# A change to a kernel

A Trainium2 kernel in raw Bass. Each change is traced through the code before it is run; then its result is given, and at the end why.

## The inputs

From the reference program:

~~~python
kernel_name = 'mk_macaron_d2_jaxref_r8_13ceb9'
~~~

The reference program's inputs, by name, type and shape:

~~~text
L0_attn_x: float32 [8, 256, 128]
L0_attn_w_qkv: float32 [384, 128]
L0_attn_b_qkv: float32 [384]
L0_attn_w_lepe: float32 [128, 1, 3]
L0_attn_b_lepe: float32 [128]
L0_ffn_router_w: float32 [64, 128]
L0_ffn_w_gate: float32 [64, 128, 96]
L0_ffn_w_up: float32 [64, 128, 96]
L0_ffn_w_down: float32 [64, 96, 128]
L0_ffn_ws_gate_up: float32 [128, 192]
L0_ffn_ws_down: float32 [96, 128]
L1_attn_Wq: float32 [128, 1024]
L1_attn_bq: float32 [1024]
L1_attn_Wk: float32 [128, 1024]
L1_attn_Wv: float32 [128, 1024]
L1_attn_Wproj: float32 [1024, 128]
L1_attn_bproj: float32 [128]
L1_attn_Wr: float32 [128, 160]
L1_attn_br: float32 [160]
L1_attn_b_nd: float32 [10, 128]
L1_ffn_Wg: float32 [128, 8]
L1_ffn_bg: float32 [8]
L1_ffn_W1: float32 [8, 128, 512]
L1_ffn_b1: float32 [8, 512]
L1_ffn_W2: float32 [8, 512, 128]
L1_ffn_b2: float32 [8, 128]
~~~

## The kernel

This version passes the check below. Parts that the changes do not touch are left out, as marked.

~~~python
from contextlib import ExitStack
import numpy as np
import concourse.bass as bass
from concourse import mybir
F32 = mybir.dt.float32
BF16 = mybir.dt.bfloat16
I32 = mybir.dt.int32
F32R = mybir.dt.float32r
ALU = mybir.AluOpType
ACT = mybir.ActivationFunctionType
AX = mybir.AxisListType
ds = bass.ds
P = 128
BATCH = 8
SEQ = 256
TOKENS = BATCH * SEQ
TILES = TOKENS // P
BLOCK = 512
EPS = 1e-5
E0, TOP0, F0, CAPACITY = 64, 8, 96, 64
E1, F1 = 8, 512
FC1 = F1 // P
class Chain:
    def __init__(self, sem, start=0):
        self.sem, self.n = sem, start
    def on(self, ins):
        self.n += 1
        ins.then_inc(self.sem, 1)
        return self.n
class Core:
    def __init__(self, nc, ctx):
        self.nc, self.ctx = nc, ctx
        self.stage_sems = []
        self.indirect_sems = [ctx.enter_context(nc.semaphore(f"indirect{i}")) for i in range(8)]
        self.indirect_counts = [0] * 8
    def sem(self, name):
        s = self.ctx.enter_context(self.nc.semaphore(name))
        self.stage_sems.append(s)
        return s
    def indirect(self, totals):
        own = [(self.indirect_sems[i], self.indirect_counts[i]) for i in range(len(totals))]
        for i, n in enumerate(totals):
            self.indirect_counts[i] += n
        return own
def wait_sent(eng, sent, n):
    sem, before = sent
    eng.wait_ge(sem, before + n)
def bcast(ap, n):
    return ap.unsqueeze(len(ap.shape)).to_broadcast(list(ap.shape) + [n])
def constants(core):
    nc, ctx = core.nc, core.ctx
    core.x = ctx.enter_context(nc.sbuf_tensor("x", [P, TILES, P], F32))
    core.ident = ctx.enter_context(nc.sbuf_tensor("ident", [P, P], F32))
    core.identb = ctx.enter_context(nc.sbuf_tensor("identb", [P, P], BF16))
    core.tri = ctx.enter_context(nc.sbuf_tensor("tri", [P, P], BF16))
    core.ones = ctx.enter_context(nc.sbuf_tensor("ones", [P, P], BF16))
    core.psum = ctx.enter_context(nc.psum_tensor("psum", [P, 8, 512], F32))
    core.bank = [core.psum[:, i, :] for i in range(8)]
    core.const_filled = core.sem("const_filled")
    core.const_ready = core.sem("const_ready")
    def pool(eng):
        eng.memset(core.ident[:, :], 0.0).then_inc(core.const_filled, 1)
        eng.memset(core.identb[:, :], 0.0).then_inc(core.const_filled, 1)
        eng.memset(core.tri[:, :], 1.0).then_inc(core.const_filled, 1)
        eng.memset(core.ones[:, :], 1.0).then_inc(core.const_ready, 1)
        eng.wait_ge(core.const_filled, 3)
        for m in (core.ident, core.identb):
            eng.affine_select(out=m[:, :], in_=m[:, :], compare_op=ALU.not_equal, fill=1.0,
                              base=0, pattern=[[-1, P]], channel_multiplier=1).then_inc(core.const_ready, 1)
        eng.affine_select(out=core.tri[:, :], in_=core.tri[:, :], compare_op=ALU.is_ge, fill=0.0,
                          base=0, pattern=[[1, P]], channel_multiplier=-1).then_inc(core.const_ready, 1)
    return pool
class LayerNorm:
    def __init__(self, core, ctx, name, xn=None):
        nc = core.nc
        self.core = core
        sb = lambda n, s, d=F32: ctx.enter_context(nc.sbuf_tensor(f"{name}_{n}", s, d))
        self.xn = sb("xn", [P, TILES, P]) if xn is None else xn
        self.xnT = sb("xnT", [P, TOKENS])
# ... lines 80 to 92 left out
    def vector(self, dve):
        c = Chain(self.chain)
        def step(ins):
            dve.wait_ge(c.sem, c.on(ins))
# ... lines 97 to 107 left out
        step(dve.tensor_tensor(t, rstd, rstd, ALU.mult))
        step(dve.tensor_tensor(t, t, ve, ALU.mult))
        step(dve.tensor_scalar(t, t, -0.5, 1.5, ALU.mult, ALU.add))
        step(dve.tensor_tensor(rstd, rstd, t, ALU.mult))
        for t in range(TILES):
            dve.tensor_scalar(self.xn[:, t, :], x[:, t, :], self.mean_var[:, t, 0:1], self.rstd[:, t:t + 1],
                              ALU.subtract, ALU.mult).then_inc(self.xn_ready, 1)
    def tensor(self, pe):
        for t in range(TILES):
            pe.wait_ge(self.xn_ready, t + 1)
            last = pe.transpose(self.ps[t // 4][:, P * (t % 4):P * (t % 4) + P], self.xn[:, t, :],
                                self.core.ident[:, :])
            if t % 4 == 3:
                last.then_inc(self.turned, 1)
    def scalar(self, act):
        act.wait_ge(self.var_ready, 1)
        act.activation(self.std[:, :], self.ve[:, :], ACT.Sqrt).then_inc(self.std_ready, 1)
        for q in range(4):
            act.wait_ge(self.turned, q + 1)
            act.activation(self.xnT[:, 512 * q:512 * q + 512], self.ps[q][:, :], ACT.Copy).then_inc(self.xnT_ready, 1)
# ... lines 128 to 133 left out
    pe.matmul(out, lhs[1], rhs[0], start=start, stop=False)
    pe.matmul(out, lhs[0], rhs[1], start=False, stop=False)
    return pe.matmul(out, lhs[0], rhs[0], start=False, stop=stop)
def mixture_one(core, name, ctx, w):
    nc = core.nc
# ... lines 139 to 151 stand in the diff
    rows = sb("rows", [P, K, TILES, ROW])
    ln = LayerNorm(core, ctx, name, xn=rows[:, 0, :, 0:P])
    empty = sb("empty", [P, ROW])
    wg = sb("wg", [P, E1])
    bg = sb("bg", [P, E1])
    logit = sb("logit", [P, TILES, 2 * E1])
    top = sb("top", [P, TILES, 8])
    repl = sb("repl", [P, TILES, 2 * E1])
    taken = sb("taken", [P, TILES, E1])
    sel = sb("sel", [P, TILES, E1], BF16)
# ... lines 162 to 177 stand in the diff
    lowp = sb("lowp", [P, TILES])
    slot = sb("slot", [P, K, TILES], I32)
    most = sb("most", [P, TILES])
    ex = sb("ex", [P, TILES, E1])
    total = sb("total", [P, TILES])
# ... lines 183 to 196 stand in the diff
    ps_logit = bank[7].rearrange("p (a n) -> p a n", a=4)
    ps_rank = bank[4][:, 0:P]
    ps_count = bank[5][:, 0:E1]
    sem = lambda n: core.sem(f"{name}_{n}")
    loaded = sem("loaded")
# ... lines 202 to 204 left out
    lower_ready = sem("lower_ready")
# ... lines 206 to 210 left out
    sel_ready = sem("sel_ready")
    chosen_ready = sem("chosen_ready")
    ranked = sem("ranked")
    counted = sem("counted")
    experts_ready = sem("experts_ready")
# ... lines 216 to 223 stand in the diff
    h_done = sem("h_done")
    relu_done = sem("relu_done")
    y_done = sem("y_done")
    y_ready = sem("y_ready")
    back_loaded = [sem(f"back_loaded{i}") for i in range(4)]
    def sync(sp):
        sp.dma_start(wg[:, :], w["Wg"]).then_inc(loaded, 16)
        sp.dma_start(bg[:, :], w["bg"].unsqueeze(0).to_broadcast([P, E1])).then_inc(loaded, 16)
        sp.wait_ge(empty_filled, 2)
# ... lines 233 to 259 stand in the diff
    def gpsimd(pool):
        pool.memset(empty[:, 0:P], 0.0).then_inc(empty_filled, 1)
        pool.iota(empty[:, P:ROW].bitcast(I32), [[0, ROW - P]], base=NOWHERE, channel_multiplier=0).then_inc(empty_filled, 1)
        pool.iota(rows[:, :, :, P:P + 1].rearrange("p k t n -> p k (t n)").bitcast(I32), [[1, K], [K, TILES]], base=0,
                  channel_multiplier=K * TILES).then_inc(numbered, 1)
# ... lines 265 to 273 stand in the diff
                           base=0, pattern=[[1, E1], [-1, E1]], channel_multiplier=0).then_inc(lower_ready, 1)
        pool.wait_ge(emptied, 16)
        pool.wait_ge(numbered, 2)
        pool.wait_ge(rows_doubled, 1)
        pool.wait_ge(slots_ready, 2)
        for k in range(K):
# ... lines 280 to 293 stand in the diff
        for q in range(4):
            pe.wait_ge(ln.xnT_ready, q + 1)
            for i in range(4 * q, 4 * q + 4):
                last = pe.matmul(ps_logit[:, i // 4, E1 * (i % 4):E1 * (i % 4) + E1], ln.xnT[:, P * i:P * i + P],
                                 wg[:, :], start=True, stop=True)
# ... lines 299 to 304 stand in the diff
                             stop=(d == TILES - 1), skip_group_check=True)
# ... lines 306 to 334 stand in the diff
            if i + 1 < PASSES:
                turn(i + 1)
            hidden(i)
            if i >= 1:
                down(i - 1)
        down(PASSES - 1)
    def scalar(act):
        ln.scalar(act)
        act.wait_ge(ln.xn_ready, TILES)
# ... lines 344 to 357 stand in the diff
        def step(ins):
            dve.wait_ge(c_.sem, c_.on(ins))
        def over_tiles(ap):
            return ap.unsqueeze(1).to_broadcast([P, TILES, E1])
        dve.wait_ge(logits_done, 1)
        dve.wait_ge(absent_filled, 1)
        step(dve.tensor_tensor(logit[:, :, 0:E1].rearrange("p (a b) e -> p a b e", b=4),
                               ps_logit[:, :, 0:4 * E1].rearrange("p a (b e) -> p a b e", b=4),
                               bg[:, :].unsqueeze(1).unsqueeze(1).to_broadcast([P, 4, 4, E1]), ALU.add))
# ... lines 367 to 370 left out
        step(dve.memset(top[:, :, K:8], ABSENT))
        for t in range(TILES):
            last = dve.match_replace(repl[:, t, :], top[:, t, :], logit[:, t, :], TAKEN)
        step(last)
        dve.tensor_scalar(sel[:, :, :], repl[:, :, 0:E1], 1.0e38, None, ALU.is_gt).then_inc(sel_ready, 1)
        step(dve.tensor_scalar(taken[:, :, :], repl[:, :, 0:E1], 1.0e38, None, ALU.is_gt))
        step(dve.tensor_reduce(chosen_f[:, :], taken[:, :, :].rearrange("p t e -> p e t"), AX.X, ALU.add))
# ... lines 378 to 387 stand in the diff
        step(dve.tensor_scalar(offset[:, :], first_tile[:, :], float(SLOTS), None, ALU.mult))
        dve.wait_ge(ranked, 1)
        step(dve.tensor_tensor(place[:, :, :], ps_rank.rearrange("p (t e) -> p t e", e=E1), over_tiles(offset[:, :]),
                               ALU.add))
        step(dve.tensor_tensor(place[:, :, :], place[:, :, :], taken[:, :, :], ALU.mult))
        dve.tensor_reduce(both[:, :], place[:, :, :], AX.X, ALU.add)
        step(dve.tensor_reduce(high[:, :], place[:, :, :], AX.X, ALU.max))
        dve.tensor_scalar(slot[:, 1, :], high[:, :], -1.0, None, ALU.add).then_inc(slots_ready, 1)
        step(dve.tensor_tensor(lowp[:, :], both[:, :], high[:, :], ALU.subtract))
# ... lines 397 to 405 stand in the diff
        step(dve.tensor_reduce(den[:, :], ex[:, :, :], AX.X, ALU.add))
# ... lines 407 to 436 stand in the diff
                for t in range(4 * q, 4 * q + 4):
                    last = dve.scalar_tensor_tensor(core.x[:, t, :], back[:, t, k, :], weight[:, k, t:t + 1],
                                                    core.x[:, t, :], ALU.mult, ALU.add)
                step(last)
    return dict(sync=sync, gpsimd=gpsimd, tensor=tensor, scalar=scalar, vector=vector)
def mixture_zero(core, name, ctx, w):
    nc = core.nc
    sb = lambda n, s, d=F32: ctx.enter_context(nc.sbuf_tensor(f"{name}_{n}", s, d))
    ln = LayerNorm(core, ctx, name)
    bank = core.bank
# ... lines 447 to 449 left out
    WSLOTS = 10
    QUADS = E0 // WE
    CE = BLOCK // CAPACITY
# ... lines 453 to 461 left out
    ex = sb("ex", [P, TILES, E0])
# ... lines 463 to 465 left out
    base = sb("base", [P, TILES, E0])
# ... lines 467 to 471 left out
    count = sb("count", [1, 1], I32)
    zeros = sb("zeros", [P, BLOCK], BF16)
# ... lines 474 to 477 left out
    S = sb("S", [P, RING, BLOCK], BF16)
# ... lines 479 to 481 left out
    act_s = sb("act_s", [F0, 2, BLOCK])
    hT = sb("hT", [F0, 2, BLOCK])
# ... lines 484 to 489 left out
    ST = sb("ST", [P, RING, BLOCK])
    summed = sb("summed", [P, P])
    sem = lambda n: core.sem(f"{name}_{n}")
# ... lines 493 to 501 left out
    weights_ready = sem("weights_ready")
# ... lines 503 to 514 left out
    w_loaded = [sem(f"w_loaded{i}") for i in range(WSLOTS)]
# ... lines 516 to 520 left out
    y_done = sem("y_done")
# ... lines 522 to 540 left out
    def sync(sp):
# ... lines 542 to 544 left out
        sp.dma_start(number[:, :], w["slot_number"].unsqueeze(0).to_broadcast([P, CAPACITY])).then_inc(loaded, 16)
        for q in range(QUADS):
            s = q % WSLOTS
            if q >= WSLOTS:
                sp.wait_ge(y_done, q - WSLOTS + 1)
            sp.dma_start(wgu[s][:, :, :], w["gate_up"][:, WE * q:WE * q + WE, :]).then_inc(w_loaded[s], 16)
            sp.dma_start(wd[s][:, :, :], w["down"][:, WE * q:WE * q + WE, :]).then_inc(w_loaded[s], 16)
    def gpsimd(pool):
        pool.memset(zeros[:, :], 0.0).then_inc(filled, 1)
        pool.memset(place[:, TILES, :], 0.0).then_inc(filled, 1)
        for i, (value, rest, parts) in enumerate(three_parts):
            for k, (full, out) in enumerate(((value, rest), (rest, parts[2]))):
                pool.wait_ge(rounded, 2 * i + (k + 1))
                pool.tensor_tensor(out, full, parts[k], ALU.subtract).then_inc(cut, 1)
# ... lines 559 to 562 left out
    def tensor(pe):
# ... lines 564 to 571 left out
        def shared(q):
            gate, up = bank[2 * (q % 2)], bank[2 * (q % 2) + 1]
            xq = ln.xnT[:, BLOCK * q:BLOCK * q + BLOCK]
            if q >= 2:
                pe.wait_ge(sh_added, q - 1)
            pe.matmul(gate[0:F0, :], wsgu[:, 0:F0], xq, start=True, stop=True)
            pe.matmul(up[0:F0, :], wsgu[:, F0:2 * F0], xq, start=True, stop=True).then_inc(sh_gu, 1)
        def shared_out(q):
            pe.wait_ge(sh_h, q + 1)
            for t in range(4):
                last = pe.matmul(bank[2 * (q % 2)][:, P * t:P * t + P], hT[:, q % 2, P * t:P * t + P], wsd[:, :],
# ... lines 583 to 590 left out
        for h in range(2):
            m = mask[:, 8 * h:8 * h + 8, :].rearrange("p t e -> p (t e)")
            pe.matmul(bank[4 + h], core.tri[:, :], m, start=True, stop=True)
            last = pe.matmul(bank[6 + h], core.ones[:, :], m, start=True, stop=True)
# ... lines 595 to 602 left out
        n = pe.value_load(count[0:1, 0:1], min_val=1, max_val=TILES)
# ... lines 604 to 606 left out
        for half in range(2):
# ... lines 608 to 612 left out
            with pe.Fori(0, n) as t:
                for k in range(HALF):
                    pe.wait_ge(s_made[half], t * HALF + (k + 1))
                    for i in range(3):
                        pe.matmul(bank[k], xpart[:, i, ds(t, 1), :].rearrange("p t n -> p (t n)"), S[:, k, :],
                                  start=False, stop=False, skip_group_check=True)
                    for j in range(WP):
                        p = (half * HALF + k) * WP + j
                        rhs = wpart[:, ds(t, 1), 2 * p:2 * p + 2, :].rearrange("p t e i -> p (t e i)")
# ... lines 622 to 628 left out
        def gate_up(q):
            s = q % WSLOTS
            pe.wait_ge(w_loaded[s], 32 * (q // WSLOTS + 1))
# ... lines 632 to 639 left out
        def turn_hidden(q):
# ... lines 641 to 643 left out
            for j in range(2):
                last = pe.transpose(turned_bank(q)[:, P * j:P * j + P], hidden[:, q % 2, j, :], core.ident[:, :])
            last.then_inc(h_turned, 1)
        def down(q):
# ... lines 648 to 657 left out
            last.then_inc(y_done, 1)
# ... lines 659 to 696 left out
    def scalar(act):
        def copy(out, in_):
            return act.activation(out, in_, ACT.Copy)
# ... lines 700 to 703 left out
        act.activation(ex[:, :, :], ex[:, :, :], ACT.Exp).then_inc(exp_done, 1)
# ... lines 705 to 709 left out
        for q in range(4):
# ... lines 711 to 714 left out
            if q == 1:
                round_part(0, 1)
                act.wait_ge(weights_ready, 1)
# ... lines 718 to 721 left out
        n = act.value_load(count[0:1, 0:1], min_val=1, max_val=TILES)
        for k in range(2 * HALF):
            act.wait_ge(gathered, k + 1)
            act.activation(XT[:, BLOCK * k:BLOCK * k + BLOCK], bank[k % HALF], ACT.Copy).then_inc(xt_ready, 1)
# ... lines 726 to 738 left out
        with act.Fori(0, n) as t:
            for k in range(CHUNKS):
                act.wait_ge(c_turned, t * CHUNKS + (k + RING + 1))
                act.wait_ge(combined, t * CHUNKS + (k + 1))
                copy(ST[:, k % RING, :].bitcast(F32R), bank[k % RING].bitcast(BF16)[:, 0:BLOCK]).then_inc(st_ready, 1)
    def vector(dve):
        ln.vector(dve)
        c = Chain(chain)
        def step(ins):
            dve.wait_ge(c.sem, c.on(ins))
        def shared_hidden(q):
# ... lines 750 to 752 left out
            dve.tensor_tensor(hT[:, q % 2, :], act_s[:, q % 2, :], bank[2 * (q % 2) + 1][0:F0, :],
                              ALU.mult).then_inc(sh_h, 1)
        def shared_add(q):
            dve.wait_ge(sh_y, q + 1)
            xq = core.x[:, 4 * q:4 * q + 4, :]
            dve.scalar_tensor_tensor(xq, bank[2 * (q % 2)].rearrange("p (t n) -> p t n", n=P), 0.5, xq,
                                     ALU.mult, ALU.add).then_inc(sh_added, 1)
        most, den = (col[:, i, :] for i in range(2))
        dve.wait_ge(logits_done, 1)
        for h in range(2):
            lg = bank[4 + h].rearrange("p (t e) -> p t e", e=E0)
            step(dve.tensor_reduce(most[:, 8 * h:8 * h + 8], lg, AX.X, ALU.max))
            step(dve.tensor_tensor(ex[:, 8 * h:8 * h + 8, :], lg, bcast(most[:, 8 * h:8 * h + 8], E0), ALU.subtract))
        dve.sem_inc(shifted, 1)
        dve.wait_ge(exp_done, 1)
        for i in range(TILES):
            last = dve.max(top[:, i, :], ex[:, i, :])
        step(last)
        shared_hidden(0)
        for i in range(TILES):
            last = dve.match_replace(repl[:, i, :], top[:, i, :], ex[:, i, :], -1.0)
# ... lines 774 to 778 left out
        step(dve.scalar_tensor_tensor(weight[:, :, :], repl[:, :, :], 0.0, ex[:, :, :], ALU.is_lt, ALU.mult))
        step(dve.tensor_reduce(den, top[:, :, :], AX.X, ALU.add))
        step(dve.reciprocal(den, den))
        step(dve.tensor_scalar(den, den, 0.5, None, ALU.mult))
        step(dve.tensor_tensor(weight[:, :, :], weight[:, :, :], bcast(den, E0), ALU.mult))
        dve.sem_inc(weights_ready, 1)
# ... lines 785 to 787 left out
        step(dve.memset(base[:, 0, :], 0.0))
        for i in range(TILES - 1):
            tot = bank[6 + i // 8][:, E0 * (i % 8):E0 * (i % 8) + E0]
            step(dve.tensor_tensor(base[:, i + 1, :], base[:, i, :], tot, ALU.add))
        step(dve.tensor_reduce(room[:, 0, :], base[0:1, :, :], AX.X, ALU.min))
        step(dve.tensor_scalar(room[:, 1, :], room[:, 0, :], float(CAPACITY), None, ALU.is_lt))
        step(dve.tensor_reduce(count_f[:, :], room[:, 1, :], AX.X, ALU.add))
# ... lines 795 to 797 left out
        for h in range(2):
            cum = bank[4 + h].rearrange("p (t e) -> p t e", e=E0)
            bh = base[:, 8 * h:8 * h + 8, :]
            step(dve.tensor_tensor(bh, bh, cum, ALU.add))
        step(dve.scalar_tensor_tensor(base[:, :, :], base[:, :, :], float(CAPACITY), base[:, :, :], ALU.is_le, ALU.mult))
        step(dve.tensor_tensor(place[:, 0:TILES, :], base[:, :, :], mask[:, :, :], ALU.mult))
# ... lines 804 to 806 left out
        n = dve.value_load(count[0:1, 0:1], min_val=1, max_val=TILES)
        def make_chunk(t, k, slot):
            return dve.tensor_tensor(S[:, slot, :].rearrange("p (t e n) -> p t e n", t=1, n=CAPACITY),
                                     bcast(place[:, ds(t, 1), CE * k:CE * k + CE], CAPACITY),
                                     number[:, :].unsqueeze(1).unsqueeze(1).to_broadcast([P, 1, CE, CAPACITY]),
                                     ALU.is_equal)
# ... lines 813 to 820 left out
        step(dve.tensor_reduce(wboth[:, :, :], bank[4][:, 0:6 * PAIRS].rearrange("p (q e i) -> p q e i", e=2, i=3),
                               AX.X, ALU.add))
# ... lines 823 to 827 left out
        def take_hidden(q):
# ... lines 829 to 831 left out
            dve.tensor_tensor(hidden[:, q % 2, :, :], gate[:, q % 2, :, :], gate_up_bank(q)[:, :, F0:2 * F0],
                              ALU.mult).then_inc(h_ready, 1)
        def take_turned(q):
            dve.wait_ge(h_turned, q + 1)
            if q >= 2:
                dve.wait_ge(y_done, q - 1)
            dve.tensor_copy(hiddenT[:, q % 2, :], turned_bank(q)).then_inc(hT_ready, 1)
        def take_outputs(g):
            dve.wait_ge(y_done, 2 * g + 2)
# ... lines 841 to 843 left out
            dve.tensor_tensor(ys_group(g), y_bank(g).rearrange("p (q n) -> p q n", n=P), bcast(wslot[:, p], P),
                              ALU.mult).then_inc(ys_ready, 1)
# ... lines 846 to 856 left out
        with dve.Fori(0, n) as t:
# ... lines 858 to 862 left out
            dve.tensor_reduce(summed[:, :], bank[6][:, 0:2 * P].rearrange("p (i n) -> p n i", i=2), AX.X,
                              ALU.add).then_inc(sum_read, 1)
            dve.wait_ge(sum_read, t + 2)
            xt = core.x[:, ds(t, 1), :].rearrange("p t n -> p (t n)")
# ... lines 867 to 872 left out
def attention_zero(core, name, ctx, w):
    nc = core.nc
    sb = lambda n, s, d=F32: ctx.enter_context(nc.sbuf_tensor(f"{name}_{n}", s, d))
    ln = LayerNorm(core, ctx, name)
    bank = core.bank
    SCALE = float(1.0 / np.sqrt(D0))
# ... lines 879 to 892 left out
    vT = sb("vT", [P, BLOCK])
    lT = sb("lT", [P, TOKENS])
# ... lines 895 to 941 left out
    def sync(sp):
        sp.dma_start(wqkv[:, :, :], w["w_qkv"]).then_inc(loaded, 16)
        sp.dma_start(bqkv[:, :, :], w["b_qkv"].unsqueeze(0).to_broadcast([P, 3, P])).then_inc(loaded, 16)
# ... lines 945 to 949 left out
    def gpsimd(pool):
# ... lines 951 to 959 left out
        pool.affine_select(out=select[:, :, :], in_=select[:, :, :], compare_op=ALU.not_equal, fill=1.0, base=0,
                           pattern=[[-1, H0], [0, P]], channel_multiplier=1).then_inc(filled, 1)
        pool.wait_ge(filled, 8)
        pool.affine_select(out=select[:, :, :], in_=select[:, :, :], compare_op=ALU.not_equal, fill=1.0, base=-H0,
                           pattern=[[-1, H0], [0, P]], channel_multiplier=1).then_inc(consts, 1)
# ... lines 965 to 980 left out
    def stack_batch(copy, b):
        s = b % 2
        t = slice(2 * b, 2 * b + 2)
        for a, copies in enumerate((
# ... lines 985 to 987 left out
            for i, slots in copies:
# ... lines 989 to 991 left out
                last = copy(dst, src.unsqueeze(2).to_broadcast([P, 2 * H0, n, D0]))
# ... lines 993 to 1002 left out
    def tensor(pe):
# ... lines 1004 to 1042 left out
        def turn_out(b, s, g, following=False):
# ... lines 1044 to 1049 left out
            for qt in range(2):
                last = pe.transpose(bank[7][:, P * qt:P * qt + P], OT[:, g % 2, P * qt:P * qt + P], core.ident[:, :])
            last.then_inc(o_turned, 1)
        def turn_convolution(b, s):
            pe.wait_ge(o_added, b * 4 + 1)
            pe.wait_ge(v_staged, b + 1)
            for qt in range(2):
                last = pe.transpose(bank[7][:, P * qt:P * qt + P], lTs[s][:, P * qt:P * qt + P], core.ident[:, :])
# ... lines 1058 to 1092 left out
        for q in range(4):
# ... lines 1094 to 1104 left out
            pe.matmul(bank[7], wqkv[:, 2, :], ln.xnT[:, BLOCK * q:BLOCK * q + BLOCK],
# ... lines 1106 to 1131 left out
    def scalar(act):
        def copy(out, in_):
            return act.activation(out, in_, ACT.Copy)
# ... lines 1135 to 1151 left out
        for q in range(4):
# ... lines 1153 to 1158 left out
            act.activation(part[0][:, :, 4 * q:4 * q + 4, :], z[:, :, :, :], ACT.Copy).then_inc(rounded, 1)
            act.wait_ge(rest_ready, 2 * q + 1)
            act.activation(part[1][:, :, 4 * q:4 * q + 4, :], rest[:, :, :, :], ACT.Copy).then_inc(rounded, 1)
# ... lines 1162 to 1173 left out
    def vector(dve):
        ln.vector(dve)
        c = Chain(chain)
        def step(ins):
            dve.wait_ge(c.sem, c.on(ins))
        dve.wait_ge(loaded, 7 * 16)
        for q in range(4):
# ... lines 1181 to 1183 left out
            for i in range(2):
                step(dve.tensor_tensor(z[:, i, :, :], bank[4 + i].rearrange("p (t n) -> p t n", n=P),
                                       bqkv[:, i, :].unsqueeze(1).to_broadcast([P, 4, P]), ALU.add))
            dve.tensor_scalar(e[:, :, :, :], z[:, :, :, :], 0.0, None, ALU.min).then_inc(neg_ready, 1)
            step(dve.tensor_tensor(V[:, 4 * q:4 * q + 4, :], bank[6].rearrange("p (t n) -> p t n", n=P),
                                   bqkv[:, 2, :].unsqueeze(1).to_broadcast([P, 4, P]), ALU.add))
# ... lines 1190 to 1192 left out
            lq = lT[:, BLOCK * q:BLOCK * q + BLOCK]
# ... lines 1194 to 1242 left out
        def finish_group(b, s, g):
# ... lines 1244 to 1247 left out
            dve.tensor_tensor(attn[:, :, :, :], o[:, :, :, 0:D0], bcast(rden[:, :, :], D0), ALU.mult).then_inc(o_scaled, 1)
# ... lines 1249 to 1284 left out
RH = 8
ZW = 3 * SPAN
MASKED = 1e9
def attention_one(core, name, ctx, w):
    nc = core.nc
    sb = lambda n, s, d=F32: ctx.enter_context(nc.sbuf_tensor(f"{name}_{n}", s, d))
    ln = LayerNorm(core, ctx, name)
    bank = core.bank
    RSCALE = float(D1) ** -0.5
    GH = RH // 2
# ... lines 1295 to 1314 left out
    SLOTS = 4
# ... lines 1316 to 1324 left out
    flat = X1[0][:, :, :].rearrange("p h n -> p (h n)")
# ... lines 1326 to 1343 left out
    x_turned = [[core.sem(f"{name}_x_turned{i}{c}") for c in range(2)] for i in range(2)]
# ... lines 1345 to 1368 left out
        which, j = kind
# ... lines 1370 to 1372 left out
    def sync(sp):
# ... lines 1374 to 1378 left out
        sp.dma_start(bp_row[:, :], w["bproj"].unsqueeze(0).to_broadcast([P, P])).then_inc(loaded, 16)
# ... lines 1380 to 1387 left out
        for s in range(2):
            for q in range(2):
                rows = z[s][q].ap().rearrange("(p h n) -> p h n", h=H1, n=ZW)
                for side in ((2 * SPAN,), (0, 2 * SPAN))[q]:
                    sp.dma_start(rows[:, :, side:side + SPAN],
                                 pad[:, :].unsqueeze(1).to_broadcast([P, H1, SPAN])).then_inc(pads_written, 16)
        for b in range(BATCH):
            s = b % 2
            for c in range(2):
# ... lines 1397 to 1408 left out
                for q in range(2):
                    turned = bass.AP(z[s][q], RH * c * ZW + 2 * SPAN - 1 - SPAN * q,
                                     [[H1 * ZW - 1, P], [ZW, RH], [1, SPAN * (q + 1)]])
                    sp.dma_start((X0, X1)[q][s][:, heads, :], turned).then_inc(x_turned[s][c], 16)
    def gpsimd(pool):
# ... lines 1414 to 1420 left out
        def split(b):
            if b >= 2:
                pool.wait_ge(piece_done, (b - 1) * PIECES)
            full, high, rest = ln.xnT[:, SEQ * b:SEQ * b + SEQ], xs[0][:, b % 2, :], xs[1][:, b % 2, :]
            high_part(pool.tensor_copy, high, full).then_inc(xs_high, 1)
            pool.wait_ge(xs_high, b + 1)
            rest_part(pool, rest, full, high).then_inc(xs_ready, 1)
# ... lines 1428 to 1435 left out
    def normalise(eng, b, h):
# ... lines 1437 to 1440 left out
        eng.tensor_scalar(pr[:, o, P:3 * P], pr[:, o, P:3 * P], rinv[:, o, 1:2], None, ALU.mult).then_inc(pn_ready, 1)
# ... lines 1442 to 1553 left out
    def store_piece(eng, is_act, b, kind):
        which, j = kind
# ... lines 1556 to 1564 left out
        elif which == "G":
# ... lines 1566 to 1568 left out
            first = RH * c + GH * half
# ... lines 1570 to 1584 left out
    def scalar(act):
# ... lines 1586 to 1588 left out
        for raw, parts in cuts:
            high_part(lambda out, in_: act.activation(out, in_, ACT.Copy), parts[0], raw).then_inc(w_high, 1)
        act.wait_ge(prep, 2)
        def probabilities(n):
            o = n % SLOTS
            act.wait_ge(l_ready, n + 1)
            if n >= SLOTS:
                act.wait_ge(p_turned, n - SLOTS + 1)
# ... lines 1597 to 1600 left out
        def take_turned(n):
# ... lines 1602 to 1604 left out
            act.activation(PT[:, n % TSLOTS, :], bank[2 + n % 2][:, 0:3 * P], ACT.Copy).then_inc(pT_ready, 1)
        def take_values(m):
# ... lines 1607 to 1610 left out
            act.activation(AT[:, c, :], bank[4 + 3 * (c % 2)][:, 0:SEQ], ACT.Copy).then_inc(aT_ready, 1)
# ... lines 1612 to 1625 left out
    def vector(dve):
        ln.vector(dve)
        dve.wait_ge(loaded, LOADS * 16)
        dve.tensor_scalar(bq[:, 1, :], bq[:, 0, :], -RSCALE, None, ALU.mult).then_inc(prep, 1)
# ... lines 1630 to 1633 left out
        dve.tensor_tensor(core.x[:, :, :], core.x[:, :, :],
                          bp_row[:, :].unsqueeze(1).to_broadcast([P, TILES, P]), ALU.add).then_inc(prep, 1)
        dve.wait_ge(prep, 2)
        def logits(b, h):
# ... lines 1638 to 1640 left out
            if n >= SLOTS:
                dve.wait_ge(p_ready, n - SLOTS + 1)
            if h % RH == 0:
                dve.wait_ge(x_turned[s][h // RH], 32 * (b // 2 + 1))
# ... lines 1645 to 1649 left out
        def invert(b, h):
            n = b * H1 + h
            dve.wait_ge(p_ready, n + 1)
            if POOL_NORMALISES and n >= SLOTS:
                dve.wait_ge(pn_ready, n - SLOTS + 1)
            dve.reciprocal(rinv[:, n % SLOTS, :], sums[:, n % SLOTS, :]).then_inc(inv_ready, 1)
# ... lines 1656 to 1677 left out
        core = Core(nc, ctx)
# ... lines 1679 to 1737 left out
    step = np.exp(np.arange(0, D0, 2, dtype=np.float32) * np.float32(-np.log(10000.0) / D0))
# ... lines 1739 to 1774 left out
~~~

## The check

Each version is built for the chip and then run in the instruction-level simulator with its race detector on. The run must end, and the outputs must be finite and agree with the reference within bounds. A version can fail by a data race, a semaphore race, a deadlock, NaN or inf, wrong values, a read of memory that it has not written, or a refusal by the build. The simulator fills memory that was never written with NaN and refuses most reads of bytes that still belong to an earlier tile.

## Change 1, to the kernel above

~~~diff
--- before.py
+++ after.py
@@ -139,13 +139,14 @@
     sb = lambda n, s, d=F32: ctx.enter_context(nc.sbuf_tensor(f"{name}_{n}", s, d))
     bank = core.bank
     K = 2
-    SLOTS = 256
-    HALVES = SLOTS // P
+    SLOTS = P
     PASSES = K * TOKENS // SLOTS + E1 - 1
     ROW = 132
-    WBUF = 6
-    YBUF = 4
-    GROUPS = ((0, 1), (1, 4), (4, 12), (12, PASSES))
+    YBUF = 6
+    WBUF = 3
+    GROUPS = ((0, 2), (2, 8), (8, 22), (22, PASSES))
+    LAST = 4
+    WARM = 18
     ABSENT = -3.0e38
     TAKEN = 3.0e38
     NOWHERE = 1 << 20
@@ -162,16 +163,21 @@
     chosen = sb("chosen", [P, E1], BF16)
     chosen_f = sb("chosen_f", [P, E1])
     lower = sb("lower", [P, E1, E1])
-    fill = sb("fill", [P, E1])
+    FULL = TOKENS // SLOTS
+    fill = sb("fill", [P, FULL])
+    full = sb("full", [P, E1, FULL])
     cmp = sb("cmp", [P, E1, E1])
     tiles_of = sb("tiles_of", [P, E1])
     first_tile = sb("first_tile", [P, E1])
     end_tile = sb("end_tile", [P, E1])
     offset = sb("offset", [P, E1])
-    tile_number = sb("tile_number", [1, PASSES])
-    tile_cmp = sb("tile_cmp", [1, PASSES, E1])
-    tile_sum = sb("tile_sum", [1, PASSES])
+    tile_number = sb("tile_number", [P, PASSES])
+    expert_number = sb("expert_number", [P, E1])
+    tile_cmp = sb("tile_cmp", [P, PASSES, E1])
+    tile_pick = sb("tile_pick", [P, PASSES, E1])
+    tile_sum = sb("tile_sum", [P, PASSES])
     tile_expert = sb("tile_expert", [1, PASSES], I32)
+    tile_bias = sb("tile_bias", [P, FC1, PASSES])
     place = sb("place", [P, TILES, E1])
     both = sb("both", [P, TILES])
     high = sb("high", [P, TILES])
@@ -183,14 +189,15 @@
     den = sb("den", [P, TILES])
     part = sb("part", [P, TILES, E1])
     weight = sb("weight", [P, K, TILES])
-    w1 = [sb(f"w1_{i}", [P, F1]) for i in range(WBUF)]
-    w2 = [sb(f"w2_{i}", [P, FC1, P]) for i in range(WBUF)]
-    b1 = [sb(f"b1_{i}", [P, FC1]) for i in range(WBUF)]
-    b2 = [sb(f"b2_{i}", [P, P]) for i in range(WBUF)]
-    xin = sb("xin", [P, PASSES * HALVES, ROW])
+    w12 = sb("w12", [P, E1, 2 * F1])
+    wt = [sb(f"wt{i}", [P, 2 * F1]) for i in range(WBUF)]
+    b1 = sb("b1", [P, E1, FC1])
+    b2 = sb("b2", [E1, P])
+    exT = sb("exT", [E1, TOKENS])
+    xin = sb("xin", [P, PASSES, ROW])
     xT = sb("xT", [P, 2, SLOTS])
     hT = sb("hT", [P, 2, FC1, SLOTS])
-    y = [sb(f"y{i}", [P, HALVES, P]) for i in range(YBUF)]
+    y = [sb(f"y{i}", [P, P]) for i in range(YBUF)]
     back = sb("back", [P, TILES, K, P])
     slots_dram = nc.dram_tensor(f"{name}_slots_dram", [PASSES * SLOTS, ROW], F32)
     back_dram = nc.dram_tensor(f"{name}_back_dram", [K * TOKENS, P], F32)
@@ -216,8 +223,15 @@
     slots_ready = sem("slots_ready")
     shifted = sem("shifted")
     exp_done = sem("exp_done")
-    rows_sent, *y_sent = core.indirect([16 * K * TILES] + [16 * HALVES * len(range(s, PASSES, YBUF)) for s in range(YBUF)])
-    w_loaded = [sem(f"w_loaded{i}") for i in range(WBUF)]
+    rows_sent, last_sent, *y_sent = core.indirect([16 * (K * TILES - LAST), 16 * LAST] + [16 * len(range(s, PASSES, YBUF)) for s in range(YBUF)])
+    w_loaded = sem("w_loaded")
+    weights_ready = sem("weights_ready")
+    copied = sem("copied")
+    ex_turned = sem("ex_turned")
+    exT_ready = sem("exT_ready")
+    b2_done = sem("b2_done")
+    b2_added = sem("b2_added")
+    bias_ready = sem("bias_ready")
     x_loaded = [sem(f"x_loaded{i}") for i in range(len(GROUPS))]
     x_turned = sem("x_turned")
     xT_ready = sem("xT_ready")
@@ -233,27 +247,19 @@
         per = PASSES * SLOTS // P
         sp.dma_start(slots_dram[:, :].rearrange("(p r) n -> p r n", p=P),
                      empty[:, :].unsqueeze(1).to_broadcast([P, per, ROW])).then_inc(emptied, 16)
-        sp.wait_ge(experts_ready, 1)
-        def weights(i):
-            s = i % WBUF
-            if i >= WBUF:
-                sp.wait_ge(y_ready, i - WBUF + 1)
-                sp.wait_ge(relu_done, FC1 * (i - WBUF + 1))
-            e = sp.value_load(tile_expert[0:1, i:i + 1], min_val=0, max_val=E1 - 1)
-            sp.dma_start(w1[s][:, :], w["W1"][ds(e, 1)].rearrange("a d f -> d (a f)")).then_inc(w_loaded[s], 16)
-            sp.dma_start(b1[s][:, :], w["b1"][:, ds(e, 1), :].rearrange("p a c -> p (a c)")).then_inc(w_loaded[s], 16)
-            sp.dma_start(w2[s][:, :, :], w["W2"][ds(e, 1)].rearrange("a (c p) d -> p (a c) d", p=P)).then_inc(w_loaded[s], 16)
-            sp.dma_start(b2[s][:, :], w["b2"][ds(e, 1), :].to_broadcast([P, P])).then_inc(w_loaded[s], 16)
-        for i in range(WBUF):
-            weights(i)
-        wait_sent(sp, rows_sent, 16 * K * TILES)
+        sp.dma_start(b1[:, :, :], w["b1"]).then_inc(w_loaded, 16)
+        sp.dma_start(b2[:, :], w["b2"]).then_inc(w_loaded, 16)
+        for e in range(E1):
+            sp.dma_start(w12[:, e, 0:F1], w["W1"][e]).then_inc(w_loaded, 16)
+            sp.dma_start(w12[:, e, F1:2 * F1].rearrange("p (c d) -> p c d", d=P),
+                         w["W2"][e].rearrange("(c p) d -> p c d", p=P)).then_inc(w_loaded, 16)
+        wait_sent(sp, rows_sent, 16 * (K * TILES - LAST))
+        wait_sent(sp, last_sent, 16 * LAST)
         for g, (first, end) in enumerate(GROUPS):
-            sp.dma_start(xin[:, HALVES * first:HALVES * end, :], slots_dram[SLOTS * first:SLOTS * end, :]
+            sp.dma_start(xin[:, first:end, :], slots_dram[SLOTS * first:SLOTS * end, :]
                          .rearrange("(a p) n -> p a n", p=P)).then_inc(x_loaded[g], 16)
-        for i in range(WBUF, PASSES):
-            weights(i)
         for s in range(YBUF):
-            wait_sent(sp, y_sent[s], 16 * HALVES * len(range(s, PASSES, YBUF)))
+            wait_sent(sp, y_sent[s], 16 * len(range(s, PASSES, YBUF)))
         rows_back = back_dram[:, :].rearrange("(p t k) d -> p t k d", p=P, k=K)
         for q in range(4):
             sp.dma_start(back[:, 4 * q:4 * q + 4, :, :], rows_back[:, 4 * q:4 * q + 4, :, :]).then_inc(back_loaded[q], 16)
@@ -265,9 +271,11 @@
         pool.memset(rows[:, :, :, P + 1:ROW], 0.0).then_inc(numbered, 1)
         pool.memset(logit[:, :, E1:2 * E1], ABSENT).then_inc(absent_filled, 1)
         pool.memset(lower[:, :, :], 1.0).then_inc(lower_filled, 1)
-        pool.iota(fill[:, :], [[SLOTS, E1]], base=0, channel_multiplier=0,
+        pool.iota(fill[:, :], [[SLOTS, FULL]], base=0, channel_multiplier=0,
                   allow_small_or_imprecise_dtypes=True).then_inc(lower_ready, 1)
         pool.iota(tile_number[:, :], [[1, PASSES]], base=0, channel_multiplier=0,
+                  allow_small_or_imprecise_dtypes=True).then_inc(lower_ready, 1)
+        pool.iota(expert_number[:, :], [[1, E1]], base=0, channel_multiplier=0,
                   allow_small_or_imprecise_dtypes=True).then_inc(lower_ready, 1)
         pool.wait_ge(lower_filled, 1)
         pool.affine_select(out=lower[:, :, :], in_=lower[:, :, :], compare_op=ALU.is_gt, fill=0.0,
@@ -280,14 +288,14 @@
             for t in range(TILES):
                 pool.indirect_dma_start(slots_dram[:, :], bass.IndirectOffsetOnAxis(ap=slot[:, k, t:t + 1], axis=0),
                                         rows[:, k, t, :], None, bounds_check=PASSES * SLOTS - 1,
-                                        oob_is_err=False).then_inc(rows_sent[0], 16)
+                                        oob_is_err=False).then_inc(
+                                            (rows_sent if k * TILES + t < K * TILES - LAST else last_sent)[0], 16)
         for i in range(PASSES):
             pool.wait_ge(y_ready, i + 1)
-            for a in range(HALVES):
-                pool.indirect_dma_start(back_dram[:, :],
-                                        bass.IndirectOffsetOnAxis(ap=xin[:, HALVES * i + a, P:P + 1].bitcast(I32), axis=0),
-                                        y[i % YBUF][:, a, :], None, bounds_check=K * TOKENS - 1,
-                                        oob_is_err=False).then_inc(y_sent[i % YBUF][0], 16)
+            pool.indirect_dma_start(back_dram[:, :],
+                                    bass.IndirectOffsetOnAxis(ap=xin[:, i, P:P + 1].bitcast(I32), axis=0),
+                                    y[i % YBUF][:, :], None, bounds_check=K * TOKENS - 1,
+                                    oob_is_err=False).then_inc(y_sent[i % YBUF][0], 16)
     def tensor(pe):
         ln.tensor(pe)
         pe.wait_ge(loaded, 32)
@@ -299,6 +307,7 @@
         last.then_inc(logits_done, 1)
         pe.wait_ge(sel_ready, 1)
         flat = sel[:, :, :].rearrange("p t e -> p (t e)")
+        sel_flat = flat.unsqueeze(1).to_broadcast([P, 4, P])
         pe.matmul(ps_rank, core.tri[:, :], flat, start=True, stop=False, skip_group_check=True)
         for d in range(1, TILES):
             last = pe.matmul(ps_rank[:, E1 * d:P], core.ones[:, :], flat[:, 0:E1 * (TILES - d)], start=False,
@@ -306,29 +315,45 @@
         last.then_inc(ranked, 1)
         pe.wait_ge(chosen_ready, 1)
         pe.matmul(ps_count, core.ones[:, :], chosen[:, :], start=True, stop=True).then_inc(counted, 1)
+        pe.wait_ge(weights_ready, 1)
+        for t in range(TILES):
+            last = pe.transpose(bank[t // 4][0:E1, P * (t % 4):P * (t % 4) + P], ex[:, t, :], core.ident[:, :])
+            if t % 4 == 3:
+                last.then_inc(ex_turned, 1)
+        pe.wait_ge(w_loaded, 16 * (2 + 2 * E1))
+        for q in range(4):
+            pe.wait_ge(exT_ready, q + 1)
+            for t in range(4 * q, 4 * q + 4):
+                last = pe.matmul(bank[q][:, P * (t % 4):P * (t % 4) + P], exT[:, P * t:P * t + P], b2[:, :], start=True,
+                                 stop=True)
+            last.then_inc(b2_done, 1)
+        wait_sent(pe, rows_sent, 16 * (K * TILES - LAST))
+        for i in range(WARM):
+            pe.matmul(bank[4], core.ones[:, :], sel_flat, start=True, stop=True)
         def turn(i):
             pe.wait_ge(x_loaded[next(g for g, (_, end) in enumerate(GROUPS) if i < end)], 16)
             if i >= 2:
                 pe.wait_ge(xT_ready, i - 1)
-            for a in range(HALVES):
-                last = pe.transpose(bank[6 + i % 2][:, P * a:P * a + P], xin[:, HALVES * i + a, 0:P], core.ident[:, :])
-            last.then_inc(x_turned, 1)
+            pe.transpose(bank[6 + i % 2][:, 0:P], xin[:, i, 0:P], core.ident[:, :]).then_inc(x_turned, 1)
         def hidden(i):
-            pe.wait_ge(w_loaded[i % WBUF], 64 * (i // WBUF + 1))
             pe.wait_ge(xT_ready, i + 1)
+            pe.wait_ge(copied, i + 1)
+            if i < 2:
+                pe.wait_ge(b2_added, i + 1)
+            else:
+                pe.wait_ge(relu_done, FC1 * (i - 1))
             for c in range(FC1):
-                if i >= 2:
-                    pe.wait_ge(relu_done, FC1 * (i - 2) + (c // 2 * 2 + 2))
-                pe.matmul(bank[2 * (i % 2) + c // 2][:, SLOTS * (c % 2):SLOTS * (c % 2) + SLOTS],
-                          w1[i % WBUF][:, P * c:P * c + P], xT[:, i % 2, :], start=True, stop=True).then_inc(h_done, 1)
+                last = pe.matmul(bank[i % 2][:, P * c:P * c + P], wt[i % WBUF][:, P * c:P * c + P], xT[:, i % 2, :],
+                                 start=True, stop=True)
+            last.then_inc(h_done, 1)
         def down(i):
             if i >= 2:
                 pe.wait_ge(y_ready, i - 1)
-            pe.wait_ge(relu_done, FC1 * (i + 1))
-            for a in range(HALVES):
-                for c in range(FC1):
-                    last = pe.matmul(bank[4 + i % 2][:, P * a:P * a + P], hT[:, i % 2, c, P * a:P * a + P],
-                                     w2[i % WBUF][:, c, :], start=(c == 0), stop=(c == FC1 - 1))
+            for c in range(FC1):
+                pe.wait_ge(relu_done, FC1 * i + c + 1)
+                last = pe.matmul(bank[4 + i % 2][:, 0:P], hT[:, i % 2, c, :],
+                                 wt[i % WBUF][:, F1 + P * c:F1 + P * c + P],
+                                 start=(c == 0), stop=(c == FC1 - 1))
             last.then_inc(y_done, 1)
         turn(0)
         for i in range(PASSES):
@@ -344,14 +369,17 @@
         act.activation(rows[:, 1, :, 0:P], rows[:, 0, :, 0:P], ACT.Copy).then_inc(rows_doubled, 1)
         act.wait_ge(shifted, 1)
         act.activation(ex[:, :, :], ex[:, :, :], ACT.Exp).then_inc(exp_done, 1)
+        for q in range(4):
+            act.wait_ge(ex_turned, q + 1)
+            act.activation(exT[:, BLOCK * q:BLOCK * q + BLOCK], bank[q][0:E1, :], ACT.Copy).then_inc(exT_ready, 1)
+        act.wait_ge(bias_ready, 1)
         for i in range(PASSES):
-            act.wait_ge(w_loaded[i % WBUF], 64 * (i // WBUF + 1))
             if i >= 2:
                 act.wait_ge(y_done, i - 1)
+            act.wait_ge(h_done, i + 1)
             for c in range(FC1):
-                act.wait_ge(h_done, FC1 * i + (c // 2 * 2 + 2))
-                act.activation(hT[:, i % 2, c, :], bank[2 * (i % 2) + c // 2][:, SLOTS * (c % 2):SLOTS * (c % 2) + SLOTS],
-                               ACT.Relu, bias=b1[i % WBUF][:, c:c + 1]).then_inc(relu_done, 1)
+                act.activation(hT[:, i % 2, c, :], bank[i % 2][:, P * c:P * c + P], ACT.Relu,
+                               bias=tile_bias[:, c, i:i + 1]).then_inc(relu_done, 1)
     def vector(dve):
         ln.vector(dve)
         c_ = Chain(chain)
@@ -378,10 +406,10 @@
         dve.tensor_copy(chosen[:, :], chosen_f[:, :]).then_inc(chosen_ready, 1)
         dve.tensor_tensor(ex[:, :, :], logit[:, :, 0:E1], bcast(most[:, :], E1), ALU.subtract).then_inc(shifted, 1)
         dve.wait_ge(counted, 1)
-        dve.wait_ge(lower_ready, 3)
-        step(dve.tensor_tensor(cmp[:, :, :], bcast(ps_count, E1), fill[:, :].unsqueeze(1).to_broadcast([P, E1, E1]),
-                               ALU.is_gt))
-        step(dve.tensor_reduce(tiles_of[:, :], cmp[:, :, :], AX.X, ALU.add))
+        dve.wait_ge(lower_ready, 4)
+        step(dve.tensor_tensor(full[:, :, :], bcast(ps_count, FULL),
+                               fill[:, :].unsqueeze(1).to_broadcast([P, E1, FULL]), ALU.is_gt))
+        step(dve.tensor_reduce(tiles_of[:, :], full[:, :, :], AX.X, ALU.add))
         step(dve.tensor_tensor(cmp[:, :, :], lower[:, :, :], tiles_of[:, :].unsqueeze(1).to_broadcast([P, E1, E1]),
                                ALU.mult))
         step(dve.tensor_reduce(first_tile[:, :], cmp[:, :, :], AX.X, ALU.add))
@@ -397,9 +425,10 @@
         dve.tensor_scalar(slot[:, 0, :], lowp[:, :], -1.0, None, ALU.add).then_inc(slots_ready, 1)
         step(dve.tensor_tensor(end_tile[:, :], first_tile[:, :], tiles_of[:, :], ALU.add))
         step(dve.tensor_tensor(tile_cmp[:, :, :], bcast(tile_number[:, :], E1),
-                               end_tile[0:1, :].unsqueeze(1).to_broadcast([1, PASSES, E1]), ALU.is_ge))
+                               end_tile[:, :].unsqueeze(1).to_broadcast([P, PASSES, E1]), ALU.is_ge))
         step(dve.tensor_reduce(tile_sum[:, :], tile_cmp[:, :, :], AX.X, ALU.add))
-        dve.tensor_scalar(tile_expert[:, :], tile_sum[:, :], float(E1 - 1), None, ALU.min).then_inc(experts_ready, 1)
+        step(dve.tensor_scalar(tile_sum[:, :], tile_sum[:, :], float(E1 - 1), None, ALU.min))
+        dve.tensor_copy(tile_expert[:, :], tile_sum[0:1, :]).then_inc(experts_ready, 1)
         dve.wait_ge(exp_done, 1)
         step(dve.tensor_reduce(total[:, :], ex[:, :, :], AX.X, ALU.add))
         step(dve.tensor_tensor(ex[:, :, :], ex[:, :, :], taken[:, :, :], ALU.mult))
@@ -407,30 +436,54 @@
         step(dve.scalar_tensor_tensor(den[:, :], total[:, :], 1e-9, den[:, :], ALU.mult, ALU.add))
         step(dve.reciprocal(den[:, :], den[:, :]))
         step(dve.tensor_scalar(den[:, :], den[:, :], 0.5, None, ALU.mult))
-        step(dve.tensor_tensor(ex[:, :, :], ex[:, :, :], bcast(den[:, :], E1), ALU.mult))
+        dve.tensor_tensor(ex[:, :, :], ex[:, :, :], bcast(den[:, :], E1), ALU.mult).then_inc(weights_ready, 1)
+        dve.wait_ge(weights_ready, 1)
         for k, where in ((1, high), (0, lowp)):
             step(dve.tensor_tensor(part[:, :, :], place[:, :, :], bcast(where[:, :], E1), ALU.is_equal))
             step(dve.tensor_tensor(part[:, :, :], part[:, :, :], ex[:, :, :], ALU.mult))
             step(dve.tensor_reduce(weight[:, k, :], part[:, :, :], AX.X, ALU.add))
+        step(dve.tensor_tensor(tile_cmp[:, :, :], bcast(tile_sum[:, :], E1),
+                               expert_number[:, :].unsqueeze(1).to_broadcast([P, PASSES, E1]), ALU.is_equal))
+        dve.wait_ge(w_loaded, 16 * (2 + 2 * E1))
+        for c in range(FC1):
+            step(dve.tensor_tensor(tile_pick[:, :, :], tile_cmp[:, :, :],
+                                   b1[:, :, c].unsqueeze(1).to_broadcast([P, PASSES, E1]), ALU.mult))
+            ins = dve.tensor_reduce(tile_bias[:, c, :], tile_pick[:, :, :], AX.X, ALU.add)
+            if c < FC1 - 1:
+                step(ins)
+        ins.then_inc(bias_ready, 1)
+        for q in range(4):
+            dve.wait_ge(b2_done, q + 1)
+            xq = core.x[:, 4 * q:4 * q + 4, :]
+            dve.tensor_tensor(xq, xq, bank[q].rearrange("p (t d) -> p t d", d=P), ALU.add).then_inc(b2_added, 1)
+        dve.wait_ge(experts_ready, 1)
+        expert = [dve.value_load(tile_expert[0:1, i:i + 1], min_val=0, max_val=E1 - 1) for i in range(PASSES)]
         def xT_out(i):
             dve.wait_ge(x_turned, i + 1)
             if i >= 2:
-                dve.wait_ge(h_done, FC1 * (i - 1))
+                dve.wait_ge(h_done, i - 1)
             dve.tensor_copy(xT[:, i % 2, :], bank[6 + i % 2][:, 0:SLOTS]).then_inc(xT_ready, 1)
         def y_out(i):
             dve.wait_ge(y_done, i + 1)
-            dve.wait_ge(w_loaded[i % WBUF], 64 * (i // WBUF + 1))
             if i >= YBUF:
-                wait_sent(dve, y_sent[i % YBUF], 16 * HALVES * (i // YBUF))
-            dve.tensor_tensor(y[i % YBUF][:, :, :], bank[4 + i % 2][:, 0:SLOTS].rearrange("p (a d) -> p a d", d=P),
-                              b2[i % WBUF][:, :].unsqueeze(1).to_broadcast([P, HALVES, P]), ALU.add).then_inc(y_ready, 1)
+                wait_sent(dve, y_sent[i % YBUF], 16 * (i // YBUF))
+            dve.tensor_copy(y[i % YBUF][:, :], bank[4 + i % 2][:, 0:P]).then_inc(y_ready, 1)
+        def take_weights(i):
+            if i >= WBUF:
+                dve.wait_ge(y_done, i - WBUF + 1)
+            dve.tensor_copy(wt[i % WBUF][:, :], w12[:, ds(expert[i], 1), :].rearrange("p a n -> p (a n)")).then_inc(copied, 1)
+        for i in range(WBUF):
+            take_weights(i)
         xT_out(0)
         for i in range(PASSES):
             if i + 1 < PASSES:
                 xT_out(i + 1)
+            if i >= 1 and i - 1 + WBUF < PASSES:
+                take_weights(i - 1 + WBUF)
             if i >= 1:
                 y_out(i - 1)
         y_out(PASSES - 1)
+        dve.wait_ge(b2_added, 4)
         for q in range(4):
             dve.wait_ge(back_loaded[q], 16)
             for k in range(K):
~~~

### Trace

1. Hunks in order.
 - Constants: SLOTS 256→128, so PASSES = 4096/128+7 = 39 (was 23); YBUF 6, WBUF 3, new GROUPS, LAST 4, WARM 18.
 - Buffers: `full`, `tile_pick`, `tile_bias`, `w12`, `wt`, whole `b1`/`b2`, `exT`; `tile_number`, `tile_cmp` and `tile_sum` widened to P partitions; `xin`, `xT`, `hT`, `y` reshaped.
 - Semaphores: `rows_sent` split with `last_sent`, six `y_sent`, one `w_loaded`, seven new names.
 - sync: all weights loaded up front.
 - gpsimd: `expert_number` iota, split increments, one scatter per pass.
 - tensor: `ex` transposes, b2 matmuls, warm matmuls, new bank layout.
 - scalar: `exT` copies, Relu with `tile_bias`.
 - vector: tile counts, bias selection, b2 add, `value_load`s, `take_weights`.

2. Space. New large buffers per partition: w12 32768, wt 12288, exT 8192, xin 39*132*4 = 20592, y 3072, xT 1024, hT 4096, b1 and b2 640: 82672 bytes. The old counterparts hold about 66400. The `tile_*` additions are about 3 KiB. Growth is near 19 KiB. With rows 16896, back 16384, xnT 8192, x 8192 and the small tiles, the printed sum stays around 140 KiB, below the 208 KiB usable per the Trainium skill's SBUF page. Whether other stages share this space lies in lines left out.

3. Indirect semaphores. `core.indirect` receives 2+6 = 8 totals and there are 8 `indirect_sems`; it fits exactly. `rows_sent` gets k*16+t < 28, so 28*16 = 448, and both PE and SP wait for 448: the full count, so no partial meeting. `last_sent` gets 64. y_sent: slots 0..2 get 7 passes, 3..5 get 6; `len(range(s, 39, 6))` agrees. DVE at i=6 waits for 16 on slot 0; the second scatter on slot 0 needs y_ready 7, which comes after that wait, so the increments cannot mix.

4. Counting tiles. fill = 0,128,..,1920; `full` counts f with count > 128f, up to 16 for 2048 tokens. ceil is correct. Sum of ceilings is at most 32+7 = 39 = PASSES. `lower_ready` now has fill, tile_number, expert_number and the affine_select: 4, and the wait is 4. `empty` fills 39 rows per partition of slots_dram, all 4992 rows.

5. Weight loads. Are all increments counted? b1, b2 and 8*2 matrices: 18*16 = 288; both waits are `16 * (2 + 2 * E1)` = 288. W1[e] is [128,512] into `w12[:, e, 0:512]`; W2[e] goes to p,c,d in columns 512..1023, and `down` reads `wt[..][:, F1 + P*c : +P]`: the same layout. SP issues these before waiting on rows, so that wait does not block them.

6. Banks 0–3 before the passes. PE transposes ex[:, t] into `bank[t//4][0:8]` after `weights_ready`; ex is complete then and is only read afterwards. ACT copies bank q after ex_turned q+1. PE overwrites bank q only after `exT_ready` q+1, so ACT's read has ended. DVE reads bank q after b2_done q+1. `hidden(0)` waits b2_added 1 and `hidden(1)` waits 2 before writing banks 0 and 1. Each handover has a semaphore on the engine instruction itself.

7. Warm matmuls write bank 4 with moving [P,4,128] bf16, 512 columns: one bank. ps_rank was there; DVE reads it into `place` before `weights_ready`, on which PE already waited. down(0) follows on the same PE with start=True. The Trainium skill states that matmuls start and complete in program order. ps_count in bank 5 and ps_logit in bank 7 are likewise consumed before weights_ready.

8. Passes. Is there a circular wait?
 - PE: turn(0), turn(1), hidden(0); then turn(2), hidden(1), down(0).
 - DVE: copies 0,1,2, xT_out(0), xT_out(1); i=1: xT_out(2) needs x_turned 3 and h_done 1, take_weights(3) needs y_done 1, y_out(0).
 - hidden(1) needs copied 2 and xT_ready 2, both done earlier; down(0) needs relu_done up to 4, from ACT after h_done 1. So y_done 1 arrives.
 - Middle, i=10: DVE take_weights(12) waits y_done 10, from down(9), which PE issues after turn(11) and hidden(10). hidden(10) needs copied 11, meaning take_weights(10) at DVE i=8. down(9) needs y_ready 8, from y_out(7) at i=8. No cycle.
 - Last: take_weights(38) at i=36; y_out(38) after down(38).

9. Reuse of slots. wt[12%3=0] held pass 9; y_done 10 says down(9) finished, and hidden(9) preceded it on PE. hT[i%2] is rewritten after y_done i-1, i.e. down(i-2). xT[i%2] after h_done i-1, i.e. hidden(i-2). hidden(i) in bank i%2 waits relu_done 4*(i-1), so ACT has finished pass i-2 and never shares the bank with PE. down(i) waits y_ready i-1, so DVE has finished bank 4+i%2.

10. Bias. `tile_sum` is clamped to 7 under step, compared with expert_number into tile_cmp, multiplied by b1[:, :, c] and summed into tile_bias[:, c, :]. Each product and reduce but the last is stepped; the last raises bias_ready, on which ACT waits. One SBUF start partition for all, so no quadrant issue.

11. The b2 term. exT is [8, 2048]; lhsT [8,128] against b2 [8,128] gives token rows: sum of weight_e*b2_e. ex carries taken and den with the factor 0.5, matching `weight`. y no longer adds b2, so it is counted once. core.x is updated under `b2_added`, and `dve.wait_ge(b2_added, 4)` precedes the final accumulation.

12. Registers. `expert = [dve.value_load(...) for i in range(PASSES)]` holds 39 values at once on the Vector queue, while the SP formerly took one per pass, 23 in all. The Trainium skill does not say how many registers exist; this stays an open build risk. `tile_expert` is written as I32 and `experts_ready` is waited on first, so the values are valid and bounded 0..7.

13. Weighing. No printed line leaves an access unordered, a count short or a value mislaid. The riskiest new access is the overwrite of `wt[i % WBUF]`, closed by `dve.wait_ge(y_done, i - WBUF + 1)`. The remaining doubt is a refusal over the 39 live registers. The forecast is a pass.

Verdict before the run: it passes the check (chance of passing: 75 in 100).

### Result

The version passed the check. It also gave the right result on a Trainium2 chip.

## Why change 1 passed

A near version failed with a semaphore race:

~~~text
SemaphoreRace: PE (I-4640) waits for semaphore $100 indirect0 >= 448, which can be met by Pool (I-924) (incremented it to 16), Pool (I-927) (incremented it to 32), Pool (I-930) (incremented it to 48), Pool (I-933) (incremented it to 64), Pool (I-936) (incremented it to 80), Pool (I-939) (incremented it to 96), Pool (I-942) (incremented it to 112), Pool (I-945) (incremented it to 128), Pool (I-948) (incremented it to 144), Pool (I-951) (incremented it to 160), Pool (I-954) (incremented it to 176), Pool (I-957) (incremented it to 192), Pool (I-960) (incremented it to 208), Pool (I-963) (incremented it to 224), Pool (I-966) (incremented it to 240), Pool (I-969) (incremented it to 256), Pool (I- [cut]
~~~

From that version to this one:

~~~diff
--- before.py
+++ after.py
@@ -146,4 +146,5 @@
     WBUF = 3
     GROUPS = ((0, 2), (2, 8), (8, 22), (22, PASSES))
+    LAST = 4
     WARM = 18
     ABSENT = -3.0e38
@@ -223,5 +224,5 @@
     shifted = sem("shifted")
     exp_done = sem("exp_done")
-    rows_sent, *y_sent = core.indirect([16 * K * TILES] + [16 * len(range(s, PASSES, YBUF)) for s in range(YBUF)])
+    rows_sent, last_sent, *y_sent = core.indirect([16 * (K * TILES - LAST), 16 * LAST] + [16 * len(range(s, PASSES, YBUF)) for s in range(YBUF)])
     w_loaded = sem("w_loaded")
     weights_ready = sem("weights_ready")
@@ -253,5 +254,6 @@
             sp.dma_start(w12[:, e, F1:2 * F1].rearrange("p (c d) -> p c d", d=P),
                          w["W2"][e].rearrange("(c p) d -> p c d", p=P)).then_inc(w_loaded, 16)
-        wait_sent(sp, rows_sent, 16 * K * TILES)
+        wait_sent(sp, rows_sent, 16 * (K * TILES - LAST))
+        wait_sent(sp, last_sent, 16 * LAST)
         for g, (first, end) in enumerate(GROUPS):
             sp.dma_start(xin[:, first:end, :], slots_dram[SLOTS * first:SLOTS * end, :]
@@ -287,5 +289,6 @@
                 pool.indirect_dma_start(slots_dram[:, :], bass.IndirectOffsetOnAxis(ap=slot[:, k, t:t + 1], axis=0),
                                         rows[:, k, t, :], None, bounds_check=PASSES * SLOTS - 1,
-                                        oob_is_err=False).then_inc(rows_sent[0], 16)
+                                        oob_is_err=False).then_inc(
+                                            (rows_sent if k * TILES + t < K * TILES - LAST else last_sent)[0], 16)
         for i in range(PASSES):
             pool.wait_ge(y_ready, i + 1)
@@ -325,5 +328,5 @@
                                  stop=True)
             last.then_inc(b2_done, 1)
-        wait_sent(pe, rows_sent, 16 * (K * TILES - 4))
+        wait_sent(pe, rows_sent, 16 * (K * TILES - LAST))
         for i in range(WARM):
             pe.matmul(bank[4], core.ones[:, :], sel_flat, start=True, stop=True)
~~~

The place that could most easily have broken is the early PE wait that releases the warm matmuls before all 32 row scatters are done. In the near version all 32 added 16 to `rows_sent`, 512 in total, while PE waited on that semaphore for `16 * (K * TILES - 4)` = 448. The message names that wait, "PE (I-4640) waits for semaphore $100 indirect0 >= 448", and lists Pool increments that can meet it; the list is cut.

With 512 possible, different sets of increments can supply 448. The Trainium skill's DMA page says completion is not FIFO per issuing engine and that an intermediate count does not tell which bytes have landed. The deciding rule comes from that page and the message: a wait below what DMAs in flight, with no order among their increments, can add to a shared semaphore can be met by different increments.

This version sends the first 28 scatters to `rows_sent` and the last four to `last_sent`, by `(rows_sent if k * TILES + t < K * TILES - LAST else last_sent)[0]`. Now 448 is everything `rows_sent` receives by then, so only all 28 can meet it. SP waits for both, 448 and 64, before reading `slots_dram`; its old wait for 512 was a full count as well.

In the near version the warm matmuls read only `core.ones` and `sel`, so a chip run might have shown no wrong value; not run.

The trace in hindsight. The forecast was right. Step 3 decided it: 28*16 = 448 is "the full count, so no partial meeting", with 4*16 = 64 on `last_sent` and 2+6 = 8 semaphores used. The near version's message confirms that this is the condition that matters. The final step named the overwrite of `wt` as the riskiest access; it is closed by `y_done`, but the near version broke at the wait of step 3. Step 12's open doubt, 39 loaded values on the Vector queue, is settled for the build and for the chip run. Step 2's total rested partly on left-out allocations, and the build settles that space sufficed.

To carry over. When a wait is moved ahead of the last DMAs of a stream, check that its value is everything its semaphore can have received by then, apart from increments ordered after the ones it counts; if DMAs in flight without such an order share the semaphore beyond that value, which of them met the wait is not determined.
